# A change to a kernel

A Trainium2 kernel in Tile for eight cores. Each change is traced through the code before it is run; then its result is given, and at the end why.

## The inputs

From the reference program:

~~~python
kernel_name = 'mk_rec_standalone_d1_rec_cafcfc'
_drawn_inputs = setup_float32
def setup_float32(seed: int = 0):
    np.random.seed(seed)
    _w = jnp.asarray
    def _rec_inputs():
        import jax
        import jax.numpy as jnp
        _rk = jax.random.key(0)
        r_cin_inputs = 7.22013e-05 + 1.00017 * jax.random.normal(jax.random.fold_in(_rk, 1), (1024, 32, 64), jnp.float32)
        return r_cin_inputs
    r_cin_inputs = _rec_inputs()
    def _L0_rec_setup():
        import jax, jax.numpy as jnp
        import numpy as np
        FIELD = 32
        DIM = 64
        LAYER_SIZE = (128, 128)
        def _cin(x, weights, biases):
            B, F, D = x.shape
            hidden = x
            finals = []
            n_layers = len(weights)
            for i, (w, b) in enumerate(zip(weights, biases)):
                size = w.shape[0]
                z = jnp.einsum('bhd,bfd->bhfd', hidden, x).reshape(B, hidden.shape[1] * F, D)
                y = jnp.einsum('bcd,oc->bod', z, w) + b[None, :, None]
                y = jax.nn.relu(y)
                if i != n_layers - 1:
                    hidden, direct = (y[:, :size // 2, :], y[:, size // 2:, :])
                else:
                    direct = y
                finals.append(direct)
            return jnp.concatenate(finals, axis=1).sum(-1)
        key = jax.random.key(0)
        ks = jax.random.split(key, 5)
        B = 4096
        x = jax.random.normal(ks[0], (B, FIELD, DIM), dtype=jnp.float32)
        field_nums = [FIELD]
        params = {}
        for i, size in enumerate(LAYER_SIZE):
            in_ch = field_nums[-1] * field_nums[0]
            fan = 1.0 / np.sqrt(in_ch)
            params[f'w{i}'] = jax.random.uniform(ks[1 + 2 * i % 4], (size, in_ch), minval=-fan, maxval=fan, dtype=jnp.float32)
            params[f'b{i}'] = jax.random.uniform(ks[2 + 2 * i % 4], (size,), minval=-fan, maxval=fan, dtype=jnp.float32)
            field_nums.append(size // 2)
        return {'cin_inputs': x, 'w0': params['w0'], 'b0': params['b0'], 'w1': params['w1'], 'b1': params['b1']}
    _L0_rec_all = _L0_rec_setup()
    _L0_rec_in = {k: v for k, v in _L0_rec_all.items() if k in ('w0', 'b0', 'w1', 'b1', )}
    del _L0_rec_all
    return {
        "r_cin_inputs": r_cin_inputs,
        "L0_rec_w0": _L0_rec_in["w0"],
        "L0_rec_b0": _L0_rec_in["b0"],
        "L0_rec_w1": _L0_rec_in["w1"],
        "L0_rec_b1": _L0_rec_in["b1"],
    }
def setup_float32(seed=0):
    import zlib
    import numpy as np
    out = dict(_drawn_inputs(seed))
    spreads = {}
    factors = {}
    for name, (base, spread) in spreads.items():
        noise = np.random.default_rng([zlib.crc32(name.encode()), seed]).standard_normal(out[name].shape)
        drawn = base * np.exp(spread * noise) if base else spread * noise
        out[name] = jnp.asarray(drawn.astype(out[name].dtype))
    for name, factor in factors.items():
        out[name] = (out[name] * factor).astype(out[name].dtype)
    return out
def setup_inputs():
    return {k: jnp.asarray(v).astype(jnp.bfloat16) for k, v in setup_float32(0).items()}
~~~

## The kernel

This version passes the check below.

~~~python
import concourse.bass as bass
import concourse.tile as tile
from concourse import mybir
from concourse.masks import make_identity
ACT = mybir.ActivationFunctionType
ALU = mybir.AluOpType
ENG = mybir.EngineType
BF = mybir.dt.bfloat16
F32 = mybir.dt.float32
F = 32
D = 64
BLK = 512
HALF = 64
NR = [4, 8, 8, 16, 16, 8, 4]
R0 = [sum(NR[:u]) for u in range(len(NR))]
NE = 52
def input_shard_spec():
    return {"r_cin_inputs": (("core_a", "core_b", "hbm"), None, None)}
def view(t, offset, dims):
    return bass.AP(t.tensor, t.offset + offset, dims)
def pitch(t):
    return t.ap[0][0]
def pieces(u):
    n = max(1, NR[u] // 8)
    return n, NR[u] * D // n
def kernel(tc, ins, outs):
    nc = tc.nc
    x = ins["r_cin_inputs"]
    w0, b0 = ins["L0_rec_w0"], ins["L0_rec_b0"]
    w1, b1 = ins["L0_rec_w1"], ins["L0_rec_b1"]
    out = outs[0]
    with (
        nc.allow_low_precision(reason="the sum over d stays fp32 in the engine; its one store is the bf16 output"),
        tc.sbuf_pool(name="const", bufs=1) as cst,
        tc.sbuf_pool(name="xa", bufs=2) as xa,
        tc.sbuf_pool(name="z", bufs=2) as zp,
        tc.sbuf_pool(name="h", bufs=2) as hp,
        tc.psum_pool(name="ps1", bufs=2) as ps1,
        tc.psum_pool(name="ps2", bufs=2) as ps2,
        tc.psum_pool(name="pst", bufs=2) as pst,
        tc.tile_pool(name="dram", bufs=1, space=bass.MemoryType.DRAM) as dram,
        tc.manual_schedule(engines={ENG.SP, ENG.PE, ENG.Activation, ENG.DVE, ENG.Pool}),
    ):
        scratch, loads, squares, prods, hiddens, hid, direct = {}, {}, {}, {}, {}, {}, {}
        def spread(u, engines):
            n = NR[u]
            xd = dram.tile([48, 2, n * D], BF, name="xd%d" % u)
            eng = iter(engines)
            for f0, fn in ((0, 32), (32, 16)):
                for h in range(2):
                    r0 = HALF * h + R0[u]
                    next(eng).dma_start(
                        out=xd[f0:f0 + fn, h, :].rearrange("f (b d) -> f b d", d=D),
                        in_=x[r0:r0 + n, 0:fn, :].rearrange("b f d -> f b d"))
            scratch[u] = xd
        def load(u, engines):
            W = NR[u] * D
            xd = scratch[u][:].rearrange("f h n -> f (h n)")
            row = pitch(xd)
            A = xa.tile([128, 2, W], BF, name="A%d" % u, tag="A", bufs=3)
            B = xa.tile([128, 4, 2, W], BF, name="B%d" % u, tag="B", bufs=3)
            eng = iter(engines)
            next(eng).dma_start(out=A[:].rearrange("p h n -> p (h n)"),
                                in_=view(xd, 0, [[row, F], [0, 4], [1, 2 * W]]))
            for k in range(4):
                next(eng).dma_start(out=B[:, k].rearrange("p h n -> p (h n)"),
                                    in_=view(xd, (4 * k + 1) * row, [[row, F], [row, 4], [1, 2 * W]]))
            n, w = pieces(u)
            XQ = xa.tile([128, BLK], BF, name="XQ")
            SQ = xa.tile([128, BLK], BF, name="SQ")
            next(eng).dma_start(out=XQ[0:64 * n, 0:w],
                                in_=view(xd, 0, [[w, 2 * n], [row, F], [1, w]]))
            loads[u] = A, B
            squares[u] = XQ, SQ
        def square(u):
            XQ, SQ = squares[u]
            n, w = pieces(u)
            nc.scalar.activation(SQ[0:64 * n, 0:w], XQ[0:64 * n, 0:w], ACT.Square)
        def products1(u, fine=False):
            A, B = loads[u]
            n, w = pieces(u)
            prods[u] = []
            for i in range(n):
                z = zp.tile([128, 4, 2, w], BF, name="z1", tag="z1", bufs=3)
                cols = slice(w * i, w * i + w)
                for k0, kn in ([(k, 1) for k in range(4)] if fine else [(0, 4)]):
                    nc.vector.tensor_tensor(
                        out=z[:, k0:k0 + kn],
                        in0=A[:, :, cols].unsqueeze(1).to_broadcast([128, kn, 2, w]),
                        in1=B[:, k0:k0 + kn, :, cols], op=ALU.mult)
                prods[u].append(z)
        def matmuls1(u):
            SQ = squares[u][1]
            n, w = pieces(u)
            psH = [ps1.tile([128, BLK], F32, name="psH") for i in range(n)]
            psD = [ps1.tile([128, BLK], F32, name="psD") for i in range(n)]
            for i in range(n):
                for k in range(4):
                    for half, pp in ((0, psH[i]), (1, psD[i])):
                        for h in range(2):
                            nc.tensor.matmul(
                                pp[64 * h:64 * h + 64, 0:w],
                                lhsT=w0T[:, k, 64 * half:64 * half + 64],
                                rhs=prods[u][i][:, k, h, :], start=(k == 0), stop=False,
                                tile_position=(0, 64 * h))
            for half, ps in ((0, psH), (1, psD)):
                for q in range(2 * n):
                    h, i = divmod(q, n)
                    nc.tensor.matmul(
                        ps[i][64 * h:64 * h + 64, 0:w],
                        lhsT=w0T[32 * q:32 * q + 32, 4, 64 * half:64 * half + 64],
                        rhs=SQ[32 * q:32 * q + 32, 0:w], start=False, stop=True,
                        tile_position=(32 * q, 64 * h))
            direct[u] = psD
            hiddens[u] = psH
        def relu1(u, i):
            n, w = pieces(u)
            Hs = hp.tile([64, 2, w], BF, name="Hs", tag="Hs", bufs=3)
            for h in range(2):
                p = slice(64 * h, 64 * h + 64)
                nc.scalar.activation(Hs[:, h], hiddens[u][i][p, 0:w], ACT.Relu, bias=b0h[p])
            hid[u, i] = Hs
        def replicate(u, i, engines):
            n, w = pieces(u)
            hv = hid[u, i][:].rearrange("p h n -> p (h n)")
            ph = pitch(hv)
            H = hp.tile([128, 4, 2, w], BF, name="H", tag="H", bufs=4)
            eng = iter(engines)
            for t, row, f0, fn in ((0, 0, 0, 32), (1, 32, 0, 32), (2, 16, 0, 32),
                                   (3, 48, 0, 16), (3, 0, 16, 16)):
                next(eng).dma_start(
                    out=H[4 * f0:4 * (f0 + fn), t].rearrange("p h n -> p (h n)"),
                    in_=view(hv, row * ph, [[ph, fn], [0, 4], [1, 2 * w]]))
            hid[u, i] = H
        def sums(acc, rows, bias, r, col):
            junk = hp.tile([128, BLK], BF, name="junk", bufs=1)
            for j in range(rows):
                nc.scalar.activation(
                    junk[:, D * j:D * j + D], acc[:, D * j:D * j + D], ACT.Relu, bias=bias[:],
                    accum_out=r[:, col + j:col + j + 1])
        def column(u, i):
            n, w = pieces(u)
            c = R0[u] + (w // D) * i
            return (1, c - NE) if c >= NE else (0, c)
        def sums1(u, i):
            n, w = pieces(u)
            late, col = column(u, i)
            sums(direct[u][i], w // D, b0d, res1[late], col)
        def layer2(u, i, h, fine=False):
            A, B = loads[u]
            n, w = pieces(u)
            acc = ps2.tile([128, BLK], F32, name="acc")
            for t in (0, 2):
                z = zp.tile([128, 2, 4, w], BF, name="z2", tag="z2", bufs=5)
                for t0, tn in ((0, 1), (1, 1)) if fine else ((0, 2),):
                    nc.vector.tensor_tensor(
                        out=z[:, t0:t0 + tn],
                        in0=hid[u, i][:, t + t0:t + t0 + tn, h, :].unsqueeze(2).to_broadcast([128, tn, 4, w]),
                        in1=B[:, :, h, w * i:w * i + w].unsqueeze(1).to_broadcast([128, tn, 4, w]), op=ALU.mult)
                for tt in range(2):
                    for k in range(4):
                        c = 4 * (t + tt) + k
                        nc.tensor.matmul(acc[:, 0:w], lhsT=w1T[:, c, :], rhs=z[:, tt, k, :],
                                         start=(c == 0), stop=(c == 15))
            late, col = column(u, i)
            return lambda: sums(acc, w // D, b1t, res2[late][:, h], col)
        def transposed(r1, r2, rows, name):
            pt = pst.tile([rows, 3, 128], BF, name="pt")
            nc.tensor.transpose(pt[:, 0, :], r1[:], ident[:])
            for h in range(2):
                nc.tensor.transpose(pt[:, 1 + h, :], r2[:, h, :], ident[:])
            return pt
        def gather(pt, rows, r0, name, copy):
            mine = cst.tile([rows, 2, 192], BF, name="mine" + name)
            copy(mine[:, :, 0:64], pt[:, 0, :].rearrange("p (h o) -> p h o", h=2))
            copy(mine[:, :, 64:192], pt[:, 1:3, :])
            every = cst.tile([rows, 8, 2, 192], BF, name="every" + name)
            with tc.collective(replica_groups=[list(range(8))], shared_outs=[every[:]], sems=1) as cc:
                (recv,) = cc.sems
                cc.remote_dma_broadcast_einops(
                    every[:].rearrange("p r h o -> p r (h o)"), mine[:].rearrange("p h o -> p (h o)"),
                    remote_sem=recv, repeat="R p f -> S p R f")
                cc.wait_inc(recv, 16, acquire=[every[:]])
            nc.sync.dma_start(
                out=out.rearrange("(rh b) o -> b rh o", b=HALF)[r0:r0 + rows],
                in_=every[:].rearrange("p r h o -> p (r h) o"))
        def act_copy(o, i):
            nc.scalar.activation(o, i, ACT.Copy)
        S, P, C = nc.sync, nc.gpsimd, nc.scalar
        spread(0, (S, C, P, P))
        w0s = cst.tile([128, F, F], BF, name="w0s")
        S.dma_start(out=w0s[:].rearrange("o h f -> o (h f)"), in_=w0[:, :])
        w1s = cst.tile([128, 2 * F, F], BF, name="w1s")
        P.dma_start(out=w1s[:].rearrange("o h f -> o (h f)"), in_=w1[:, :])
        ident = cst.tile([128, 128], BF, name="ident")
        make_identity(nc, ident[:])
        spread(1, (P, P, P, P))
        warm = cst.tile([128, 1], F32, name="warm")
        nc.vector.memset(warm[:], 0.0)
        act_copy(warm[:], warm[:])
        load(0, (S, S, S, P, P, S))
        load(1, (S,) * 6)
        b0h = cst.tile([128, 1], BF, name="b0h")
        b0d = cst.tile([128, 1], BF, name="b0d")
        b1t = cst.tile([128, 1], BF, name="b1t")
        P.dma_start(out=b0h[0:64, :], in_=b0[0:64].unsqueeze(1))
        P.dma_start(out=b0h[64:128, :], in_=b0[0:64].unsqueeze(1))
        P.dma_start(out=b0d[0:64, :], in_=b0[64:128].unsqueeze(1))
        P.dma_start(out=b0d[64:128, :], in_=b0[64:128].unsqueeze(1))
        P.dma_start(out=b1t[:, :], in_=b1[:].unsqueeze(1))
        spread(2, (P,) * 4)
        w0e = zp.tile([128, F, 48], BF, name="w0e", tag="z2", bufs=5)
        w0f = w0s[:].rearrange("o h f -> o f h")
        nc.vector.tensor_add(out=w0e[:, :, 0:32], in0=w0s[:], in1=w0f)
        nc.vector.tensor_add(out=w0e[:, :, 32:48], in0=w0s[:, :, 0:16], in1=w0f[:, :, 0:16])
        we, p0 = w0e[:], pitch(w0e[:])
        twice = view(we, 16, [[p0, 128], [49, F]])
        nc.vector.tensor_scalar_mul(twice, twice, 0.5)
        w0g = cst.tile([128, 5, 128], BF, name="w0g")
        nc.vector.tensor_copy(w0g[:, 0:4].rearrange("o k (f q) -> o k f q", q=4),
                              view(we, 1, [[p0, 128], [4, 4], [49, F], [1, 4]]))
        nc.vector.tensor_copy(w0g[:, 4].rearrange("o (q f) -> o q f", q=4),
                              view(w0s[:], 0, [[pitch(w0s[:]), 128], [0, 4], [F + 1, F]]))
        w0T = cst.tile([128, 5, 128], BF, name="w0T")
        pt0 = pst.tile([128, 8, 128], BF, name="pt")
        for k in range(5):
            nc.tensor.transpose(pt0[:, k, :], w0g[:, k], ident[:])
        act_copy(w0T[:], pt0[:, 0:5, :])
        square(0)
        products1(0, fine=True)
        w1e = zp.tile([128, 2 * F, 48], BF, name="w1e", tag="z2", bufs=5)
        nc.vector.tensor_copy(w1e[:, :, 0:32], w1s[:])
        nc.vector.tensor_copy(w1e[:, :, 32:48], w1s[:, :, 0:16])
        p1 = pitch(w1e[:])
        w1g = zp.tile([128, 16, 128], BF, name="w1g", tag="z2", bufs=5)
        w1T = cst.tile([128, 16, 128], BF, name="w1T")
        for t, row, f0, fn in ((0, 0, 0, 32), (1, 32, 0, 32), (2, 16, 0, 32), (3, 48, 0, 16), (3, 0, 16, 16)):
            nc.vector.tensor_copy(
                w1g[:, 4 * t:4 * t + 4].rearrange("o k (f q) -> o k f q", q=4)[:, :, f0:f0 + fn],
                view(w1e[:], 48 * row + f0 + 1, [[p1, 128], [4, 4], [49, fn], [1, 4]]))
        res1 = [cst.tile([128, NE], BF, name="res1e"), cst.tile([128, HALF - NE], BF, name="res1l")]
        res2 = [cst.tile([128, 2, NE], BF, name="res2e"), cst.tile([128, 2, HALF - NE], BF, name="res2l")]
        def block(u, i, h, *between, fine=False):
            finish = layer2(u, i, h, fine)
            for f, *args in between:
                f(*args)
            finish()
        def layer1(u, *replicas):
            matmuls1(u)
            for i, engines in enumerate(replicas):
                relu1(u, i)
                replicate(u, i, engines)
        matmuls1(0)
        relu1(0, 0)
        replicate(0, 0, (S, P, S, P, S))
        for t in range(2):
            pt = pst.tile([128, 8, 128], BF, name="pt")
            for k in range(8):
                nc.tensor.transpose(pt[:, k, :], w1g[:, 8 * t + k], ident[:])
            act_copy(w1T[:, 8 * t:8 * t + 8, :], pt[:])
        square(1)
        products1(1)
        load(2, (S,) * 6)
        layer1(1, (P,) * 5)
        spread(3, (S,) * 4)
        load(3, (S,) * 6)
        sums1(0, 0)
        block(0, 0, 0, fine=True)
        block(0, 0, 1, (square, 2), (products1, 2))
        layer1(2, (P,) * 5)
        spread(4, (S,) * 4)
        load(4, (S,) * 6)
        sums1(1, 0)
        block(1, 0, 0)
        sums1(2, 0)
        block(1, 0, 1, (square, 3), (products1, 3))
        layer1(3, (P,) * 5, (P,) * 5)
        spread(5, (S,) * 4)
        load(5, (S,) * 6)
        spread(6, (S,) * 4)
        load(6, (S,) * 6)
        block(2, 0, 0)
        sums1(3, 0)
        block(2, 0, 1)
        sums1(3, 1)
        block(3, 0, 0, (square, 4), (products1, 4))
        layer1(4, (P,) * 5, (P,) * 5)
        block(3, 0, 1)
        sums1(4, 0)
        block(3, 1, 0)
        sums1(4, 1)
        block(3, 1, 1)
        block(4, 0, 0, (square, 5), (products1, 5))
        layer1(5, (P,) * 5)
        block(4, 0, 1)
        sums1(5, 0)
        block(4, 1, 0, (square, 6), (products1, 6))
        layer1(6, (P,) * 5)
        block(4, 1, 1)
        sums1(6, 0)
        block(5, 0, 0)
        finish = layer2(5, 0, 1)
        pt = transposed(res1[0], res2[0], NE, "e")
        gather(pt, NE, 0, "e", act_copy)
        finish()
        block(6, 0, 0)
        block(6, 0, 1)
        pt = transposed(res1[1], res2[1], HALF - NE, "l")
        gather(pt, HALF - NE, NE, "l", nc.vector.tensor_copy)
~~~

## The check

Each version is built for the chip and then run in the instruction-level simulator with its race detector on. The run must end, and the outputs must be finite and agree with the reference within bounds. A version can fail by a data race, a semaphore race, a deadlock, NaN or inf, wrong values, a read of memory that it has not written, or a refusal by the build. The simulator fills memory that was never written with NaN and refuses most reads of bytes that still belong to an earlier tile. Tile gives a tile its slot at its first write; tiles of one tag take their slots in the order in which the code first writes them, while other ready work may be reordered; a deadlock over slots is found when the kernel is built.

## Change 1, to the kernel above

~~~diff
--- before.py
+++ after.py
@@ -41,7 +41,7 @@
         tc.tile_pool(name="dram", bufs=1, space=bass.MemoryType.DRAM) as dram,
         tc.manual_schedule(engines={ENG.SP, ENG.PE, ENG.Activation, ENG.DVE, ENG.Pool}),
     ):
-        scratch, loads, squares, prods, hiddens, hid, direct = {}, {}, {}, {}, {}, {}, {}
+        scratch, loads, squares, prods, hiddens, hid, hid_s, direct = {}, {}, {}, {}, {}, {}, {}, {}
         def spread(u, engines):
             n = NR[u]
             xd = dram.tile([48, 2, n * D], BF, name="xd%d" % u)
@@ -75,7 +75,26 @@
         def square(u):
             XQ, SQ = squares[u]
             n, w = pieces(u)
-            nc.scalar.activation(SQ[0:64 * n, 0:w], XQ[0:64 * n, 0:w], ACT.Square)
+            g, w = (64 * n, w) if u else (32, 2 * w)
+            nc.scalar.activation(SQ[0:g, 0:w], XQ[0:g, 0:w], ACT.Square)
+        def spread_pe(u, A, B, XQ):
+            n = 2 * NR[u] * D
+            for j, dst in enumerate([A[:]] + [B[:, k] for k in range(4)]):
+                ps = (ps2.tile([128, BLK], F32, name="acc") if j % 2 else
+                      ps1.tile([128, BLK], F32, name="psD"))
+                pw = pitch(turn32[:])
+                sel = (view(turn32[:], 0, [[pw, F], [1, F], [0, 4]]) if j == 0 else
+                       view(turn32[:], 4 * j - 3, [[pw, F], [1, F], [1, 4]]))
+                nc.tensor.matmul(ps[:, 0:n], lhsT=sel, rhs=XQ[0:F, 0:n], start=True, stop=True)
+                nc.scalar.activation(dst.rearrange("p h n -> p (h n)"), ps[:, 0:n], ACT.Copy)
+        def replicate_pe(u, H, t, row):
+            n = 2 * NR[u] * D
+            ps = (ps2.tile([128, BLK], F32, name="acc") if t % 2 else
+                  ps1.tile([128, BLK], F32, name="psD"))
+            sel = view(turn64[:], row, [[pitch(turn64[:]), 64], [1, F], [0, 4]])
+            nc.tensor.matmul(ps[:, 0:n], lhsT=sel, rhs=hid_s[u].rearrange("p h n -> p (h n)"),
+                             start=True, stop=True)
+            nc.scalar.activation(H[:, t].rearrange("p h n -> p (h n)"), ps[:, 0:n], ACT.Copy)
         def products1(u, fine=False):
             A, B = loads[u]
             n, w = pieces(u)
@@ -106,11 +125,12 @@
             for half, ps in ((0, psH), (1, psD)):
                 for q in range(2 * n):
                     h, i = divmod(q, n)
+                    r0, c0 = (32 * q, 0) if u else (0, w * h)
                     nc.tensor.matmul(
                         ps[i][64 * h:64 * h + 64, 0:w],
-                        lhsT=w0T[32 * q:32 * q + 32, 4, 64 * half:64 * half + 64],
-                        rhs=SQ[32 * q:32 * q + 32, 0:w], start=False, stop=True,
-                        tile_position=(32 * q, 64 * h))
+                        lhsT=w0T[r0:r0 + 32, 4, 64 * half:64 * half + 64],
+                        rhs=SQ[r0:r0 + 32, c0:c0 + w], start=False, stop=True,
+                        tile_position=(r0, 64 * h))
             direct[u] = psD
             hiddens[u] = psH
         def relu1(u, i):
@@ -187,18 +207,29 @@
         def act_copy(o, i):
             nc.scalar.activation(o, i, ACT.Copy)
         S, P, C = nc.sync, nc.gpsimd, nc.scalar
-        spread(0, (S, C, P, P))
+        ident = cst.tile([128, 128], BF, name="ident")
+        make_identity(nc, ident[:])
+        W0 = NR[0] * D
+        XQ0 = xa.tile([128, BLK], BF, name="XQ")
+        for h, eng in ((0, S), (1, P)):
+            eng.dma_start(out=XQ0[0:F, W0 * h:W0 * h + W0].rearrange("f (b d) -> f b d", d=D),
+                          in_=x[HALF * h:HALF * h + NR[0]].rearrange("b f d -> f b d"))
         w0s = cst.tile([128, F, F], BF, name="w0s")
-        S.dma_start(out=w0s[:].rearrange("o h f -> o (h f)"), in_=w0[:, :])
+        C.dma_start(out=w0s[:].rearrange("o h f -> o (h f)"), in_=w0[:, :])
+        spread(1, (S, S, P, P))
         w1s = cst.tile([128, 2 * F, F], BF, name="w1s")
         P.dma_start(out=w1s[:].rearrange("o h f -> o (h f)"), in_=w1[:, :])
-        ident = cst.tile([128, 128], BF, name="ident")
-        make_identity(nc, ident[:])
-        spread(1, (P, P, P, P))
         warm = cst.tile([128, 1], F32, name="warm")
         nc.vector.memset(warm[:], 0.0)
         act_copy(warm[:], warm[:])
-        load(0, (S, S, S, P, P, S))
+        turn32 = cst.tile([F, 2, F], BF, name="turn32")
+        nc.vector.tensor_copy(turn32[:], ident[0:F, 0:F].unsqueeze(1).to_broadcast([F, 2, F]))
+        turn64 = cst.tile([64, 2, 64], BF, name="turn64")
+        nc.vector.tensor_copy(turn64[:], ident[0:64, 0:64].unsqueeze(1).to_broadcast([64, 2, 64]))
+        A0 = xa.tile([128, 2, W0], BF, name="A0", tag="A", bufs=3)
+        B0 = xa.tile([128, 4, 2, W0], BF, name="B0", tag="B", bufs=3)
+        loads[0] = A0, B0
+        squares[0] = XQ0, xa.tile([128, BLK], BF, name="SQ")
         load(1, (S,) * 6)
         b0h = cst.tile([128, 1], BF, name="b0h")
         b0d = cst.tile([128, 1], BF, name="b0d")
@@ -209,10 +240,11 @@
         P.dma_start(out=b0d[64:128, :], in_=b0[64:128].unsqueeze(1))
         P.dma_start(out=b1t[:, :], in_=b1[:].unsqueeze(1))
         spread(2, (P,) * 4)
+        spread_pe(0, A0, B0, XQ0)
         w0e = zp.tile([128, F, 48], BF, name="w0e", tag="z2", bufs=5)
         w0f = w0s[:].rearrange("o h f -> o f h")
         nc.vector.tensor_add(out=w0e[:, :, 0:32], in0=w0s[:], in1=w0f)
-        nc.vector.tensor_add(out=w0e[:, :, 32:48], in0=w0s[:, :, 0:16], in1=w0f[:, :, 0:16])
+        nc.vector.tensor_copy(w0e[:, :, 32:48], w0e[:, :, 0:16])
         we, p0 = w0e[:], pitch(w0e[:])
         twice = view(we, 16, [[p0, 128], [49, F]])
         nc.vector.tensor_scalar_mul(twice, twice, 0.5)
@@ -250,23 +282,33 @@
             for i, engines in enumerate(replicas):
                 relu1(u, i)
                 replicate(u, i, engines)
-        matmuls1(0)
-        relu1(0, 0)
-        replicate(0, 0, (S, P, S, P, S))
-        for t in range(2):
+        load(2, (S,) * 6)
+        spread(3, (S,) * 4)
+        def prep_w1(t):
             pt = pst.tile([128, 8, 128], BF, name="pt")
             for k in range(8):
                 nc.tensor.transpose(pt[:, k, :], w1g[:, 8 * t + k], ident[:])
-            act_copy(w1T[:, 8 * t:8 * t + 8, :], pt[:])
+            return lambda: act_copy(w1T[:, 8 * t:8 * t + 8, :], pt[:])
+        matmuls1(0)
+        relu1(0, 0)
         square(1)
-        products1(1)
-        load(2, (S,) * 6)
+        products1(1, fine=True)
+        hid_s[0] = hid[0, 0][:]
+        H0 = hp.tile([128, 4, 2, W0], BF, name="H", tag="H", bufs=4)
+        hid[0, 0] = H0
+        copy0 = prep_w1(0)
+        replicate_pe(0, H0, 0, 0)
+        replicate_pe(0, H0, 1, 32)
+        copy0()
+        copy1 = prep_w1(1)
+        replicate_pe(0, H0, 2, 16)
+        replicate_pe(0, H0, 3, 48)
+        copy1()
         layer1(1, (P,) * 5)
-        spread(3, (S,) * 4)
         load(3, (S,) * 6)
         sums1(0, 0)
         block(0, 0, 0, fine=True)
-        block(0, 0, 1, (square, 2), (products1, 2))
+        block(0, 0, 1, (square, 2), (products1, 2, True))
         layer1(2, (P,) * 5)
         spread(4, (S,) * 4)
         load(4, (S,) * 6)
~~~

### Trace

1. Hunks in order.
 - A dict `hid_s` is added.
 - `square` uses 32 rows by 2w columns for u=0. `spread_pe` and `replicate_pe` are new: PE selection matmuls into tags `acc` and `psD`, evacuated by ACT.
 - `matmuls1` gets `r0, c0` for the SQ operand.
 - The prologue is rewritten: `ident` moves up, `XQ0` is loaded from `x` directly, `spread(0)` and `load(0)` go, `turn32` and `turn64` are added, and `A0`, `B0` become PE-filled. `w0s` moves to the ACT queue and `spread(1)` to S,S,P,P.
 - `w0e[:, :, 32:48]` is now a copy of `w0e[:, :, 0:16]`.
 - `load(2)` and `spread(3)` move ahead of `matmuls1(0)`. `prep_w1` splits transposes from copies. `H0` comes from PE, and `products1` for u=1 and u=2 is fine-grained.

2. Are the selections in `spread_pe` the right fields? NR[0]=4, so n = 2*4*64 = 512. At j=0, `[[pw,F],[1,F],[0,4]]` sends output row 4f+q to column f, the old `[[row,F],[0,4],...]`. At j=1 the offset is 1 and the column is f+q+1. At j=4 the offset is 13 and the maximum is 13+31+3 = 47, below the 64 elements of a `turn32` row. Columns 32..47 are the second copy's 0..15, the fields that `xd` rows 32..47 held. Values match: one bf16 times 1.0 per output, evacuated to bf16 exactly.

3. Is XQ0 laid out as A and B expect? The DMAs fill `XQ0[0:F, W0*h:W0*h+W0]` with W0=256, rows `HALF*h` to +4. Columns are (h b d), matching `p h n -> p (h n)`. The matmuls read `XQ0[0:F, 0:512]`, wholly written.

4. Square for u=0: `SQ[0:32, 0:512]` is written. In `matmuls1`, n=1, so q=0,1 gives h=q, r0=0, c0=0 or 256, and w=256. Stationary rows 0:32 of `w0T[:, 4]` are one of four equal replicas, since `w0g[:, 4]` is filled with step `[0, 4]`. Tile position (0, 64h) agrees with the operands' start partitions and with output rows 64h. For u=1 (n=1) and u=3 (n=2) the old expressions return.

5. `w0e` copy: columns 0:16 hold w + wT, and the copy runs before `tensor_scalar_mul(twice, ...)`. Columns 32:48 therefore get the un-halved value that the second add gave. Source and destination are disjoint columns. Same numbers.

6. `replicate_pe`: `hid_s[0]` is `hid[0, 0][:]`, taken after `relu1(0, 0)` and before the rebinding to `H0`, so it names Hs [64,2,256]. For row 48, columns 48..79 in a 128-element `turn64` row are 48..63 then 0..15, matching the old pairs (3,48,0,16) and (3,0,16,16). Rows 0, 32 and 16 also match t=0,1,2. All four t slices of H0 are written before `block(0, 0, 0)`.

7. Operand rules: output is [128, 512] fp32, one 2 KiB bank; K is 32 or 64 from partition 0; M is 32*4 = 128. The Trainium skill's page "SBUF — State Buffer" makes partitions come from dim 0 with one row per step and later dims element steps. `[[pw,F],[1,F],[0,4]]` obeys this. It states no limit excluding repeated or overlapping stationary columns. A residual build risk stays, without a line for refusal.

8. Do names still share tags? `XQ0` passes `name="XQ"`. The passing code has `pt0 = pst.tile(..., name="pt")`. Tags by variable would make pt0 and pt four banks beside six others, ten of eight, so the name is the tag. PSUM stays at psH 2, psD 2, acc 2, pt 2: eight banks. SBUF grows by 128 + 256 bytes per partition, before padding.

9. Can psD slots deadlock? First writes run: j=0 takes one, j=2 the other, j=4 reuses j=0's after its ACT copy, and `direct[0]` takes j=2's slot or another freed one. `direct[0]` is held until `sums1(0, 0)`, later on ACT. Then t=0 takes the free slot and t=2 needs one. With fixed rotation t=2 would fall on `direct[0]` and wait for `sums1`, which sits behind t=2's own copy: a cycle. Slots come from a free pool, though, and t=0's copy precedes t=2 in code on both engines. So t=2 takes t=0's slot, and `matmuls1(1)` takes it after t=2's copy. `direct[0]` and `direct[1]` then hold both until `sums1(0, 0)`, before `layer1(2)`.

10. acc: j=1, j=3, t=1, t=3 are each freed by the copy that follows immediately, before block 0. pt: pt0 is freed by the w0T copy; `prep_w1(0)` and `prep_w1(1)` take the two slots, and `copy0` precedes the second. No wait points forward.

11. The moved `load(2)`: A2 and B2 are third of three. XQ2 is third of two and waits for XQ0's readers, `spread_pe` and `square(0)`. Both are earlier in code on PE and ACT, and nothing they need stands behind `load(2)` on SP: XQ0's DMAs and w0s were issued before. `spread(3)` writes its own DRAM tile. `load(3)` needs B0's slot, freed by the DVE in `block(0, 0, 1)`; meanwhile only SP blocks, and replicas for u=1,2 run on Pool.

12. Engine order: PE runs `matmuls1(0)`, w1 transposes, t=0, t=1, transposes, t=2, t=3. ACT runs `relu1`, `square(1)`, copies t=0, t=1, `copy0`, t=2, t=3, `copy1`. DVE finishes w1g before `products1(1)` and waits on PE for nothing there. Each ACT wait on PE names an earlier PE instruction.

13. Removed waits: the scratch[0] round trip goes, and no other line reads `scratch[0]`. PSUM sharing between PE and ACT is through tracked tiles, so each bank reuse is ordered by Tile. `ident` is written before `turn32` and `turn64` copy it on DVE. `(products1, 2, True)` reaches `fine` through `f(*args)`.

14. No fault survives. The riskiest access is the t=2 `psD` tile beside the held `direct[0]`; t=0's ACT copy in `replicate_pe` frees the slot it takes. The forecast is a pass, with a slot deadlock or a refusal of the replicated stationary operand as lesser risks.

Verdict before the run: it passes the check (chance of passing: 73 in 100).

### Result

The version was refused by the build.

~~~text
AssertionError: matmul: the stationary operand (lhsT) lowers to [[64, 32], [1, 32], [0, 4]], which must be a [K, M] pattern with exactly one free dimension (got 3 dims including the partition dim); slice or rearrange lhsT so its free dims merge (the compiler back end: "RHS AP can only have one free dimension")
~~~

## Trying a fix

The message refuses a stationary operand with two free dimensions. Its [64, 32] is the pitch of `turn32`, 2*32 elements, over F=32 partitions; [1, 32] and [0, 4] are the free pairs of `sel` at j=0 in `spread_pe`. A step of 0 inside a step of 1 cannot merge into one step. The same slip stands in the j=1..4 branch, [[64, 32], [1, 32], [1, 4]], and in `replicate_pe`, [[128, 64], [1, 32], [0, 4]]. The `sel` lines added by the change set it off; step 7 checked only partitions and element steps. A repair can supply each selection as 128 adjacent columns. Nine DVE copies through the same views into `pick32` and `pick64` do that once, as `w0g` is filled, and keep the PE replication.

~~~diff
--- before.py
+++ after.py
@@ -83,15 +83,11 @@
                 ps = (ps2.tile([128, BLK], F32, name="acc") if j % 2 else
                       ps1.tile([128, BLK], F32, name="psD"))
-                pw = pitch(turn32[:])
-                sel = (view(turn32[:], 0, [[pw, F], [1, F], [0, 4]]) if j == 0 else
-                       view(turn32[:], 4 * j - 3, [[pw, F], [1, F], [1, 4]]))
-                nc.tensor.matmul(ps[:, 0:n], lhsT=sel, rhs=XQ[0:F, 0:n], start=True, stop=True)
+                nc.tensor.matmul(ps[:, 0:n], lhsT=pick32[:, j, :], rhs=XQ[0:F, 0:n], start=True, stop=True)
                 nc.scalar.activation(dst.rearrange("p h n -> p (h n)"), ps[:, 0:n], ACT.Copy)
-        def replicate_pe(u, H, t, row):
+        def replicate_pe(u, H, t):
             n = 2 * NR[u] * D
             ps = (ps2.tile([128, BLK], F32, name="acc") if t % 2 else
                   ps1.tile([128, BLK], F32, name="psD"))
-            sel = view(turn64[:], row, [[pitch(turn64[:]), 64], [1, F], [0, 4]])
-            nc.tensor.matmul(ps[:, 0:n], lhsT=sel, rhs=hid_s[u].rearrange("p h n -> p (h n)"),
+            nc.tensor.matmul(ps[:, 0:n], lhsT=pick64[:, t, :], rhs=hid_s[u].rearrange("p h n -> p (h n)"),
                              start=True, stop=True)
             nc.scalar.activation(H[:, t].rearrange("p h n -> p (h n)"), ps[:, 0:n], ACT.Copy)
@@ -227,4 +223,15 @@
         turn64 = cst.tile([64, 2, 64], BF, name="turn64")
         nc.vector.tensor_copy(turn64[:], ident[0:64, 0:64].unsqueeze(1).to_broadcast([64, 2, 64]))
+        pick32 = cst.tile([F, 5, 128], BF, name="pick32")
+        for j in range(5):
+            nc.vector.tensor_copy(
+                pick32[:, j].rearrange("p (f q) -> p f q", q=4),
+                view(turn32[:], 4 * j - 3 if j else 0,
+                     [[pitch(turn32[:]), F], [1, F], [1 if j else 0, 4]]))
+        pick64 = cst.tile([64, 4, 128], BF, name="pick64")
+        for t, row in enumerate((0, 32, 16, 48)):
+            nc.vector.tensor_copy(
+                pick64[:, t].rearrange("p (f q) -> p f q", q=4),
+                view(turn64[:], row, [[pitch(turn64[:]), 64], [1, F], [0, 4]]))
         A0 = xa.tile([128, 2, W0], BF, name="A0", tag="A", bufs=3)
         B0 = xa.tile([128, 4, 2, W0], BF, name="B0", tag="B", bufs=3)
@@ -298,10 +305,10 @@
         hid[0, 0] = H0
         copy0 = prep_w1(0)
-        replicate_pe(0, H0, 0, 0)
-        replicate_pe(0, H0, 1, 32)
+        replicate_pe(0, H0, 0)
+        replicate_pe(0, H0, 1)
         copy0()
         copy1 = prep_w1(1)
-        replicate_pe(0, H0, 2, 16)
-        replicate_pe(0, H0, 3, 48)
+        replicate_pe(0, H0, 2)
+        replicate_pe(0, H0, 3)
         copy1()
         layer1(1, (P,) * 5)
~~~

Every `lhsT` in `spread_pe` and `replicate_pe` is now a [32, 128] or [64, 128] slice with one free dimension of step 1, holding the columns that the views named. The two tiles add 1280 + 1024 bytes per partition, for a total near 201 KB against 208 KiB usable. The copies precede `spread_pe` and wait only for `ident` and the doubled tiles. What may still show is a fault hidden by the refusal, such as a cycle over the `psD` slots; the order of the copies speaks against it. Chance of passing: 80 in 100.

The patched version passed the check.

The pass confirms that contiguous `pick32` and `pick64` columns satisfy the build and give right values; it was not run on a chip. For the check the patch cures the fault. It keeps the PE replication at the price of nine DVE copies and 2304 bytes per partition. The cause says step 7 "checked only partitions and element steps"; that step also checks "one 2 KiB bank", K and M. The `pick32` and `pick64` hunks were not tested apart.

## Why change 1 failed

The rule comes from the message: lhsT must be a [K, M] pattern with exactly one free dimension. Free dims that merge into one would satisfy it. For that an outer step has to equal the inner step times the inner count, and none of the three hand-built selections does so. The kernel before the change kept the rule because every lhsT was a plain slice of `w0T` or `w1T`, with one free dim of step 1.

On a chip. The build refuses this version, so no program exists and nothing reaches a chip.

The trace in hindsight. Step 7 went wrong in its weighing. It said `[[pw,F],[1,F],[0,4]]` "obeys this", from the rule of the SBUF page, and then noted only a "residual build risk". That rule settles where partitions come from, not how many free dims a stationary operand may have. Keeping it was taken as leave for two free dims. Step 14 then drew the false conclusion "No fault survives" and named the t=2 `psD` tile as the riskiest access, with the refused operand only as a lesser risk.

The printed code hinted otherwise. Every older lhsT, such as `w0T[:, k, 64 * half:64 * half + 64]` and `w1T[:, c, :]`, has one contiguous free dim. Replicated fields were first expanded by a DVE copy, as in `w0g[:, 4]` with `[0, 4]`.

The patched version keeps the order of the `psD` tiles that step 9 traces, and it passes, so the feared slot deadlock did not arise. No second fault showed.

To carry over. When a change hands a matmul without `perf_mode=DoubleRow` an lhsT with more than one free dim, such as a hand-built `view`, try to merge them: an outer step must equal the inner step times the inner count, or this build refuses it. Columns such as `[1, F], [0, 4]` or `[1, F], [1, 4]` do not merge and were first copied into a contiguous tile here.
